# A change to a kernel

A Trainium2 kernel in raw Bass. Each change is traced through the code before it is run; then its result is given, and at the end why.

## The inputs

From the reference program:

~~~python
kernel_name = 'mk_gnn_preln_d4_gnn_r32_31c725'
~~~

The reference program's inputs, by name, type and shape:

~~~text
x: float32 [3125, 64]
src: int32 [100000]
dst: int32 [100000]
edge_attr_4: float32 [100000, 4]
edge_type_8: int32 [100000]
edge_weight1: float32 [100000, 1]
L0_gnn_W: float32 [64, 64]
L0_gnn_a: float32 [128]
L1_gnn_WM: float32 [4, 128, 64]
L1_gnn_bM: float32 [4, 64]
L1_gnn_WU: float32 [4, 1216, 64]
L1_gnn_bU: float32 [4, 64]
L1_gnn_gamma_t: float32 [4, 64]
L1_gnn_beta_t: float32 [4, 64]
L1_gnn_Wmix: float32 [4, 64, 64]
L1_gnn_bmix: float32 [4, 64]
L1_gnn_gamma_o: float32 [4, 64]
L1_gnn_beta_o: float32 [4, 64]
L2_gnn_W1: float32 [8, 64, 64]
L2_gnn_Q1: float32 [8, 64, 4]
L2_gnn_K1: float32 [8, 64, 4]
L2_gnn_b1: float32 [64]
L2_gnn_W2: float32 [8, 64, 64]
L2_gnn_Q2: float32 [8, 64, 4]
L2_gnn_K2: float32 [8, 64, 4]
L2_gnn_b2: float32 [64]
L3_gnn_weight: float32 [8, 64, 64]
L3_gnn_h_bias: float32 [64]
L3_gnn_loop_weight: float32 [64, 64]
~~~

## The kernel

This version passes the check below. Parts that the changes do not touch are left out, as marked.

~~~python
import concourse.bass as bass
from concourse import mybir
from contextlib import ExitStack
f32, i32, bf16 = mybir.dt.float32, mybir.dt.int32, mybir.dt.bfloat16
ALU, ACT, AX = mybir.AluOpType, mybir.ActivationFunctionType, mybir.AxisListType
P = 128
N = 3125
T = 25
NP = P * T
E = 100000
C = 784
BIGB, SMALLB = 28, 14
EP = P * C
F = 64
REL = 8
LAYERS = 4
FULL = N // T
BIG = 1.0e30
G = 4
GROUPS = [range(k, min(k + G, T)) for k in range(0, T, G)]
BIG_GROUPS = [range(k, min(k + 2 * G, T)) for k in range(0, T, 2 * G)]
FIFTH = T // 5
PICK = 3
OWN = SMALLB - PICK
GPICK = 7
RING = 5
NO_EDGE = 1 << 20
ROUND = 12582912.0
class Steps:
    def __init__(self, eng, sem):
        self.eng, self.sem, self.n = eng, sem, 0
    def add(self, ins):
        ins.then_inc(self.sem, 1)
        self.n += 1
        return self.n
    def wait(self, n=None):
        self.eng.wait_ge(self.sem, self.n if n is None else n)
    def do(self, ins):
        self.add(ins)
        self.wait()
    def reset(self):
        if self.n:
            self.wait()
            self.eng.sem_clear(self.sem)
            self.n = 0
class Attention:
    def __init__(self, heads, rels):
        self.H, self.R = heads, rels
        self.D = F // heads
        self.D1 = self.D + 1
        self.A = heads * self.D1
        self.W = self.A + heads
        self.GW = F + heads
        self.QW = rels * heads
GAT, RGAT = Attention(1, 1), Attention(4, REL)
PNA_W = 4 * F
PNA_M = 3 * F
def pairs(b):
    return C // (2 * b)
def gnn(nc, t):
    ctx = ExitStack()
    with ctx:
        def sb(name, shape, dt=f32):
            return ctx.enter_context(nc.sbuf_tensor(name, shape, dt))
        def sem(name):
            return ctx.enter_context(nc.semaphore(name))
        def dram(name, shape, dt=f32):
            return nc.dram_tensor(name, shape, dt).ap()
# ... lines 69 to 78 left out
        X = sb("X", [P, T, F])
        Hn = sb("Hn", [P, T, F])
        Bn = sb("Bn", [P, T, F])
        Y = sb("Y", [P, T, F])
        Z = sb("Z", [P, T, F])
# ... lines 84 to 108 left out
        QN = sb("QN", [P, T, 32])
        tab = sb("tab", [P, 2, REL * (F + 4)])
        XT = sb("XT", [P, 2, 512])
# ... lines 112 to 169 left out
        HQ, HT = BIGB * P, BIGB * T
        oh_q = msgs[:, 0:HQ].bitcast(bf16).rearrange("p (h q j) -> p h q j", h=2, j=BIGB)
        oh_t = msgs[:, HQ:HQ + HT].bitcast(bf16).rearrange("p (h q j) -> p h q j", h=2, j=BIGB)
        at = HQ + HT
        iota_e = msgs[:, at:at + HQ // 2].bitcast(bf16).rearrange("p (q j) -> p q j", j=BIGB)
        at += HQ // 2
        qb = msgs[:, at:at + C // 2].bitcast(bf16)
        tb = msgs[:, at + C // 2:at + C].bitcast(bf16)
        at += C
        gat_rows = msgs[:, at:at + T * GAT.GW].rearrange("p (t w) -> p t w", t=T)
        ZN = C * RGAT.QW // 7
        zeros = rows[:, 0:ZN]
        feats = msgs[:, :].rearrange("p (t w) -> p t w", t=T)
        wT8 = msgs[0:F, 0:REL * F]
        def run_rows(w, b):
            return rows[:, 0:2 * b * w].rearrange("p (h j w) -> p h j w", h=2, j=b)
        def node_rows(w):
            return nodes[:, 0:T * w].rearrange("p (t w) -> p t w", t=T)
        def messages(w, b):
            return msgs[:, 0:2 * b * w].rearrange("p (h j w) -> p h j w", h=2, j=b)
        def dst_scores(qw):
            return qx[:, 0:2 * BIGB * qw].rearrange("p (h j w) -> p h j w", h=2, j=BIGB)
# ... lines 192 to 194 left out
        PAIR = 2 * PICK * P
        near_src = spare[:, T * F:T * F + PAIR].bitcast(i32)
        near = spare[:, T * F + PAIR:T * F + PAIR + PAIR // 2].bitcast(bf16)
        tab_flat = tab[:, :, :].rearrange("p k w -> p (k w)")
        ring = [(qx if k < 3 else tab_flat)[:, k % 3 * PAIR // 2:(k % 3 + 1) * PAIR // 2].bitcast(bf16)
                for k in range(RING)]
        part_hm = Z[:, :, :].rearrange("p t f -> p (t f)").bitcast(bf16).rearrange("p (z t f) -> p z t f", z=2, t=T)
# ... lines 202 to 207 left out
        GEDGES = GPICK * P
        near_src_g = XT[:, :, :].rearrange("p k n -> p (k n)")[:, 0:GEDGES].bitcast(i32)
        near_g = qsel_flat[:, 0:GEDGES // 2].bitcast(bf16)
        nothing_g = qsel_flat[:, GEDGES // 2:GEDGES // 2 + P * 2].bitcast(bf16)[:, 0:GPICK * GAT.GW]
        ring_g = [(qx[:, 2 * BIGB:] if k < 3 else tab_flat)[:, k % 3 * GEDGES // 2:(k % 3 + 1) * GEDGES // 2].bitcast(bf16)
                  for k in range(RING)]
        parts_g = [x[:, :, :].rearrange("p t f -> p (t f)").bitcast(bf16)[:, 0:T * GAT.GW].rearrange(
            "p (t w) -> p t w", t=T) for x in (Bn, Y, Z)]
        psT = [ctx.enter_context(nc.psum_tensor(f"psT{k}", [P, 512], f32)) for k in range(2)]
        psO = [ctx.enter_context(nc.psum_tensor(f"psO{k}", [P, 512], f32)) for k in range(2)]
        psS = [ctx.enter_context(nc.psum_tensor(f"psS{k}", [P, 512], f32)) for k in range(2)]
        psR = ctx.enter_context(nc.psum_tensor("psR", [P, 512], f32))
        psH = ctx.enter_context(nc.psum_tensor("psH", [P, 512], f32))
# ... lines 221 to 273 left out
        rows_in = {k: [sem(f"{k}_rows_in{h}") for h in range(2)] for k in names}
        nodes_in = {k: [sem(f"{k}_nodes_in{g}") for g in range(5 if k == "pna" else 1)] for k in names}
        fix_in = {k: sem(f"{k}_fix_in") for k in names}
        fix_out = {k: sem(f"{k}_fix_out") for k in names}
# ... lines 278 to 283 left out
        def meet(eng, who):
            eng.sem_inc(arrived, 1)
            eng.wait_ge(go[who], 1)
            eng.sem_clear(go[who])
        def meet_sp(sp):
            sp.wait_ge(arrived, 4)
            sp.sem_clear(arrived)
            for s in stage_sems:
                sp.sem_clear(s)
            for s in go.values():
                sp.sem_inc(s, 1)
        def cols(b, h, n):
            return bass.ds((b * 2 + h) * n, n)
        def bc(ap, shape):
            return ap.to_broadcast(shape)
# ... lines 299 to 301 left out
            def load(dst, src, signal=loads_in):
                sp.dma_start(dst, src).then_inc(signal, 16)
# ... lines 304 to 324 left out
            def store_node_tables(table, w, bank_q=None, qw=0):
                tv = table.rearrange("(p t r) w -> p t (r w)", p=P, t=T)
                for s in range(T):
                    sp.wait_ge(evacuated, s + 1)
                    sp.dma_start(tv[:, s, :], tab[:, s % 2, 0:REL * w]).then_inc(tab_stored[s % 2], 16)
                if bank_q is not None:
                    sp.dma_start(bank_q.rearrange("(p t) w -> p t w", p=P), QN[:, :, 0:qw]).then_inc(table_stored, 16)
# ... lines 332 to 397 left out
            def fetch(dst, table, idx, signal, bound):
                pool.indirect_dma_start(dst, None, table, bass.IndirectOffsetOnAxis(ap=idx, axis=0),
                                        bounds_check=bound, oob_is_err=False).then_inc(signal, 16)
            def put(table, src, idx, signal, bound):
                pool.indirect_dma_start(table, bass.IndirectOffsetOnAxis(ap=idx, axis=0), src, None,
                                        bounds_check=bound, oob_is_err=False).then_inc(signal, 16)
            def block_rows(table, idx, rows_of, landed, bound, n, own, b, h):
                nc.gpsimd.tensor_copy(idx_now[:, h, 0:own], idx[:, bass.ds((b * 2 + h) * n, own)]).then_inc(idx_ready, 1)
                pool.wait_ge(idx_ready, b * 2 + h + 1)
                pool.sem_inc(gathering, 1)
                for j in range(own):
                    fetch(rows_of(h, j), table, idx_now[:, h, j:j + 1], landed[h], bound)
            def first_pair(*a):
                for h in range(2):
                    block_rows(*a, 0, h)
            def other_pairs(*a):
                with pool.Fori(1, pairs(a[-2])) as b:
                    for h in range(2):
                        pool.wait_ge(rows_free, b * 2 + h - 1)
                        pool.sem_inc(gathering, 1)
                        block_rows(*a, b, h)
            def fix_and_nodes(w, n, key):
                for h in range(2):
                    pool.wait_ge(runs_stored[h], 16 * pairs(n))
                fetch(fixed[:, 0:w], runs[w], fix_i[:, 0:1], fix_in[key], EP - 1)
                pool.wait_ge(fixed_ready, 1)
                put(runs[w], fixed[:, 0:w], fix_i[:, 0:1], fix_out[key], EP - 1)
                return node_rows(w)
            def fetch_nodes(w, key):
                ns = node_rows(w)
                sems = nodes_in[key]
                for s in range(T):
                    fetch(ns[:, s, :], runs[w], end_i[:, s:s + 1], sems[s * len(sems) // T], EP)
# ... lines 431 to 493 left out
        def _(pe):
            def transposes(src, k, slots):
                if k >= 2:
                    pe.wait_ge(xt_ready, k - 1)
                for i, s in enumerate(slots):
                    last = nc.tensor.transpose(psT[k % 2][0:F, i * P:(i + 1) * P], src[:, s, :], ident[:, :])
                last.then_inc(transposed, 1)
# ... lines 501 to 562 left out
            def total(k):
                pe.wait_ge(sum_ready, k)
                nc.tensor.matmul(psR[:, 0:F], realp[:, :], fa[:, :], start=True, stop=True).then_inc(sum_done, 1)
            def carry_attention(a, k):
                last = run_rows(a.W, BIGB)[:, 1, BIGB - 1, 0:a.A]
                pe.wait_ge(sum_ready, k + 1)
                nc.tensor.transpose(psT[0][0:a.A, 0:P], before_c[:, 0:a.A], ident[:, :])
                nc.tensor.transpose(psT[0][0:a.A, P:2 * P], last, ident[:, :]).then_inc(sum_done, 1)
                pe.wait_ge(sum_ready, k + 2)
                nc.tensor.transpose(psO[0][:, 0:a.A], cD[0:a.A, 0:P], ident[0:a.A, 0:a.A])
                nc.tensor.transpose(psO[0][:, P:P + a.A], cA[0:a.A, 0:P], ident[0:a.A, 0:a.A]).then_inc(sum_done, 1)
# ... lines 574 to 606 left out
            NG = len(GROUPS)
            with pe.Fori(0, LAYERS) as layer:
# ... lines 609 to 612 left out
                last = run_rows(PNA_W, SMALLB)[:, 1, SMALLB - 1, :]
                nc.tensor.transpose(psT[0][:, 0:P], last[:, 0:P], ident[:, :])
                nc.tensor.transpose(psT[1][:, 0:P], last[:, P:2 * P], ident[:, :]).then_inc(sum_done, 1)
                pe.wait_ge(sum_ready, 2)
                nc.tensor.transpose(psO[0][:, 0:P], cA[:, 0:P], ident[:, :])
                nc.tensor.transpose(psO[0][:, P:2 * P], cD[:, 0:P], ident[:, :]).then_inc(sum_done, 1)
                for s in range(T + 1):
                    if s < T:
                        k = NG + s
                        if s % FIFTH == 0:
                            pe.wait_ge(act_done, s // FIFTH + 1)
                        pe.wait_ge(xt_ready, k - 1)
                        for i in range(3):
                            nc.tensor.transpose(psT[k % 2][:, i * P:(i + 1) * P], feats[:, s, i * P:(i + 1) * P], ident[:, :])
                        nc.tensor.transpose(psT[k % 2][0:F, 3 * P:4 * P], Hn[:, s, :], ident[:, :]).then_inc(transposed, 1)
                    if s >= 1:
                        k = NG + s - 1
                        pe.wait_ge(xt_ready, k + 1)
                        pe.wait_ge(evacuated, k - 1)
                        for i in range(3):
                            nc.tensor.matmul(psO[k % 2][:, 0:3 * F], XT[:, k % 2, i * P:(i + 1) * P],
                                             wu[:, i, :, :].rearrange("p g n -> p (g n)"), start=(i == 0), stop=False)
                        nc.tensor.matmul(psO[k % 2][:, 0:F], XT[0:F, k % 2, 3 * P:4 * P], wu0[:, :], start=False,
                                         stop=True).then_inc(product_done, 1)
                total(3)
                total(4)
                pe.wait_ge(operands_ready, 2)
                pair_products(Y, wmix_two, F, NG + T, BIG_GROUPS)
                total(5)
                total(6)
                meet(pe, "pe")
            for k in range(2):
                relation_products(wrel[k])
                carry_attention(RGAT, 0)
                meet(pe, "pe")
            relation_products(wrel[2])
            pe.wait_ge(sum_ready, 1)
            nc.tensor.transpose(psT[0][0:F, 0:P], run_rows(F, SMALLB)[:, 1, SMALLB - 1, :], ident[:, :]).then_inc(sum_done, 1)
            pe.wait_ge(sum_ready, 2)
            nc.tensor.transpose(psO[0][:, 0:F], cD[0:F, 0:P], ident[0:F, 0:F]).then_inc(sum_done, 1)
        @block.scalar
        def _(act):
            asked = [0]
            def func(out, in_, fn, **kw):
                asked[0] += 1
                act.wait_ge(act_asked, asked[0])
                nc.scalar.activation(out, in_, fn, **kw).then_inc(act_done, 1)
            def end():
                asked[0] = 0
                meet(act, "act")
            def group_copies(k0, per_slot=False):
                for g, slots in enumerate(GROUPS):
                    k, n = k0 + g, len(slots) * P
                    act.wait_ge(transposed, k + 1)
                    if k >= 2:
                        act.wait_ge(product_done, G * (g - 1) if per_slot else k - 1)
                    nc.scalar.copy(XT[0:F, k % 2, 0:n], psT[k % 2][0:F, 0:n]).then_inc(xt_ready, 1)
            def pair_copies(k0, groups):
                for g, slots in enumerate(groups):
                    k, n = k0 + g, len(slots) // 2 * P
                    act.wait_ge(transposed, k + 1)
                    if k >= 2:
                        act.wait_ge(product_done, k - 1)
                    if len(slots) % 2:
                        last = nc.scalar.copy(XT[0:F, k % 2, n:n + P], psT[k % 2][0:F, n:n + P])
                    if n:
                        last = nc.scalar.copy(XT[:, k % 2, 0:n], psT[k % 2][:, 0:n])
                    last.then_inc(xt_ready, 1)
            def layer_norm():
                func(s1[:, :], s2[:, :], ACT.Sqrt)
            def load_near(u, src, table):
                act.dma_start(src, t[table][bass.ds(u, 1), :].rearrange("b e -> (b e)").partition_broadcast(P)).then_inc(
                    near_in, 16)
            def next_near(u, out, src, table):
                act.wait_ge(near_in, u * 16 + 16)
                nc.scalar.activation(out, src, ACT.Identity, bias=first_node[:, 0:1]).then_inc(near_ready, 1)
                act.wait_ge(near_ready, u + 1)
                act.sem_inc(gathering, 1)
                load_near(u + 1, src, table)
            def edge_attention(a, picks=False):
                mv = messages(a.A, BIGB)
                near_of = (near_g, near_src_g, "gat_near")
                if picks:
                    act.wait_ge(parts_ready, 1)
                    load_near(0, *near_of[1:])
                    next_near(0, *near_of)
                    act.sem_inc(picked_free, 1)
                with act.Fori(0, pairs(BIGB)) as b:
                    for h in range(2):
                        if picks:
                            u = b * 2 + h
                            act.wait_ge(onehot_ready, u * T + T)
                            next_near(u + 1, *near_of)
                            act.wait_ge(picked_done, u + 1)
                            act.wait_ge(msgs_free, u + 1)
                            nc.scalar.copy(gath[:, h, BIGB - GPICK:, 0:GAT.GW], psH[:, 0:GPICK * GAT.GW].rearrange(
                                "p (j w) -> p j w", j=GPICK)).then_inc(picked_in, 1)
                            act.wait_ge(picked_in, u + 1)
                            act.sem_inc(picked_free, 1)
                        act.wait_ge(scores_ready, b * 2 + h + 1)
                        nc.scalar.activation(decay[:, 0:a.H, :], decay[:, 0:a.H, :], ACT.Exp).then_inc(msgs_ready, 1)
                        nc.scalar.activation(mv[:, h].rearrange("p j (k d) -> p j k d", k=a.H)[:, :, :, a.D],
                                             expo[:, :, 0:a.H], ACT.Exp).then_inc(msgs_ready, 1)
                if picks:
                    act.wait_ge(near_in, 16 * (2 * pairs(BIGB) + 2))
                func(cB[0:a.A, :], cB[0:a.A, :], ACT.Exp)
                func(cC[0:a.A, :], cC[0:a.A, :], ACT.Exp)
                func(fw[:, 0:2, 0:a.H], fw[:, 0:2, 0:a.H], ACT.Exp)
            layer_norm()
            group_copies(0)
            func(s2[:, :], s1[:, :], ACT.Ln)
            edge_attention(GAT, True)
            func(Z[:, :, :], Z[:, :, :], ACT.Exp)
            layer_norm()
            end()
            NG = len(GROUPS)
            with act.Fori(0, LAYERS) as layer:
                pair_copies(0, GROUPS)
                mv = messages(PNA_M, SMALLB)
                def messages_of(rows_, b, h, some):
                    nc.scalar.activation(mv[:, h, some, 0:F], rows_, ACT.Copy, scale=-1.0).then_inc(msgs_ready, 1)
                    nc.scalar.activation(mv[:, h, some, F:2 * F], rows_, ACT.Copy).then_inc(msgs_ready, 1)
                    nc.scalar.activation(mv[:, h, some, 2 * F:], rows_, ACT.Square).then_inc(msgs_ready, 1)
                def gathered_messages(b, h):
                    act.wait_ge(msgs_free, b * 2 + h + 1)
                    act.sem_inc(gathering, 1)
                    now = slice(h * SMALLB, (h + 1) * SMALLB)
                    nc.scalar.activation(cont_now[:, now], cont[:, cols(b, h, SMALLB)], ACT.Copy).then_inc(msgs_ready, 1)
                    nc.scalar.activation(negs_now[:, now], start[:, cols(b, h, SMALLB)], ACT.Copy,
                                         scale=-BIG).then_inc(msgs_ready, 1)
                    act.wait_ge(rows_in["pna"][h], (layer * pairs(SMALLB) + b + 1) * 16 * OWN)
                    messages_of(landing[h], b, h, slice(0, OWN))
                    act.wait_ge(msgs_ready, (b * 2 + h) * 8 + 5 + 3 * h)
                    act.sem_inc(rows_free, 1)
                def picked_messages(b, h):
                    messages_of(picked[:, h].rearrange("p (j f) -> p j f", j=PICK), b, h, slice(OWN, SMALLB))
                def pair_messages(b, more):
                    gathered_messages(b, 0)
                    if more:
                        act.wait_ge(onehot_ready, b * T + T)
                        next_near(b + 1, *near_of)
                    act.wait_ge(picked_done, b + 1)
                    picked_messages(b, 0)
                    act.wait_ge(msgs_free, b * 2 + 2)
                    picked_messages(b, 1)
                    act.wait_ge(msgs_ready, b * 16 + 11)
                    act.sem_inc(picked_free, 1)
                    gathered_messages(b, 1)
                near_of = (near, near_src, "pna_near")
                load_near(0, *near_of[1:])
                next_near(0, *near_of)
                act.sem_inc(picked_free, 1)
                last = pairs(SMALLB) - 1
                with act.Fori(0, last) as b:
                    pair_messages(b, True)
                pair_messages(last, False)
                act.wait_ge(near_in, 16 * (last + 2))
                for s in range(T + 1):
                    if s < T:
                        k = NG + s
                        if s % FIFTH == 0:
                            some = slice(s, s + FIFTH)
                            func(feats[:, some, 3 * F:4 * F], feats[:, some, 4 * F:5 * F], ACT.Sqrt, bias=tiny[:, 0:1])
                        act.wait_ge(transposed, k + 1)
                        act.wait_ge(product_done, k - 1)
                        nc.scalar.copy(XT[:, k % 2, 0:3 * P], psT[k % 2][:, 0:3 * P])
                        nc.scalar.copy(XT[0:F, k % 2, 3 * P:], psT[k % 2][0:F, 3 * P:]).then_inc(xt_ready, 1)
                    if s >= 1:
                        act.wait_ge(product_done, NG + s)
                        nc.scalar.copy(Y[:, s - 1, :], psO[(NG + s - 1) % 2][:, 0:F]).then_inc(base_ready, 1)
                func(fb[:, :], fc[:, :], ACT.Sqrt)
                pair_copies(NG + T, BIG_GROUPS)
                func(fb[:, :], fc[:, :], ACT.Sqrt)
                end()
            for k in range(2):
                if k == 0:
                    layer_norm()
                group_copies(0, per_slot=True)
                edge_attention(RGAT)
                if k:
                    layer_norm()
                end()
            group_copies(0, per_slot=True)
        @block.vector
        def _(dve):
            st = Steps(dve, dve_steps)
            V = nc.vector
            asked, sums = [0], [0]
            def tt(out, a, b, op):
                st.do(V.tensor_tensor(out, a, b, op))
            def ts(out, a, x, op, y=None, op1=None):
                if y is None:
                    st.do(V.tensor_scalar(out, a, x, None, op))
                else:
                    st.do(V.tensor_scalar(out, a, x, y, op, op1))
            def copy(out, a):
                st.do(V.tensor_copy(out, a))
            def ask(wait=True):
                asked[0] += 1
                dve.sem_inc(act_asked, 1)
                if wait:
                    dve.wait_ge(act_done, asked[0])
            def ask_pe(wait=True):
                sums[0] += 1
                dve.sem_inc(sum_ready, 1)
                if wait:
                    dve.wait_ge(sum_done, sums[0])
            def end():
                st.reset()
                asked[0] = sums[0] = 0
                meet(dve, "dve")
            def over_t(x, w=F):
                return bc(x.unsqueeze(2), [P, x.shape[1], w])
            def over_f(x):
                return bc(x.unsqueeze(1), [P, T, F])
            def layer_norm():
                st.do(V.tensor_reduce(s3[:, :], X[:, :, :], AX.X, ALU.add))
                ts(s3[:, :], s3[:, :], 1.0 / F, ALU.mult)
                tt(Hn[:, :, :], X[:, :, :], over_t(s3[:, :]), ALU.subtract)
                tt(Z[:, :, :], Hn[:, :, :], Hn[:, :, :], ALU.mult)
                st.do(V.tensor_reduce(s2[:, :], Z[:, :, :], AX.X, ALU.add))
                ts(s2[:, :], s2[:, :], 1.0 / F, ALU.mult, 1e-5, ALU.add)
                ask()
                st.do(V.reciprocal(s3[:, :], s1[:, :]))
                tt(Hn[:, :, :], Hn[:, :, :], over_t(s3[:, :]), ALU.mult)
                ts(Hn[:, :, :], Hn[:, :, :], 0.0, ALU.max)
            def batch_norm(buf, squares, gamma, beta):
                def sum_of(of):
                    st.do(V.tensor_reduce(fa[:, :], of.rearrange("p t f -> p f t"), AX.X, ALU.add))
                    ask_pe()
                sum_of(buf)
                ts(fb[:, :], psR[:, 0:F], 1.0 / N, ALU.mult)
                tt(buf, buf, over_f(fb[:, :]), ALU.subtract)
                tt(squares, buf, buf, ALU.mult)
                sum_of(squares)
                ts(fc[:, :], psR[:, 0:F], 1.0 / N, ALU.mult, 1e-5, ALU.add)
                ask()
                st.do(V.reciprocal(fb[:, :], fb[:, :]))
                tt(fb[:, :], fb[:, :], gamma, ALU.mult)
                tt(buf, buf, over_f(fb[:, :]), ALU.mult)
                tt(buf, buf, over_f(beta), ALU.add)
            def block_masks(b, h, n, extra=None):
                st.add(V.tensor_copy(cont_now[:, 0:n], cont[:, cols(b, h, n)]))
                st.add(V.tensor_scalar(negs_now[:, 0:n], start[:, cols(b, h, n)], -BIG, None, ALU.mult))
                if extra is not None:
                    st.add(V.tensor_copy(extra_now[:, 0:n], extra[:, cols(b, h, n)]))
                st.wait()
            def finish_block(h):
                st.wait()
                dve.sem_inc(block_done[h], 1)
                st.reset()
            def one_hot(hots, of, u, s):
                dve.wait_ge(onehot_used, u * T + s + 1)
                V.tensor_scalar(hots[s % RING], of, float(s), None, ALU.is_equal).then_inc(onehot_ready, 1)
            def split(of, table, rest):
                copy(of[0], table)
                tt(rest, table, of[0], ALU.subtract)
                copy(of[1], rest)
                tt(rest, rest, of[1], ALU.subtract)
                copy(of[2], rest)
            def scan(out, data0, data1, initial, op0, op1):
                return V.tensor_tensor_scan(out, data0, data1, initial, op0, op1)
            def evacuate(k0, n, take, groups=GROUPS):
                for g, slots in enumerate(groups):
                    k = k0 + g
                    dve.wait_ge(product_done, k + 1)
                    take(slice(slots[0], slots[-1] + 1), psO[k % 2][:, 0:len(slots) * n].rearrange(
                        "p (s n) -> p s n", n=n))
                    st.wait()
                    dve.sem_inc(evacuated, 1)
            def edge_attention(a, key, picks=0):
                n = BIGB
                landed = rows_in[key]
                rv, mv, qv = run_rows(a.W, n), messages(a.A, n), dst_scores(a.QW)
                st.do(V.memset(rv[:, 1, n - 1, :], 0.0))
                st.do(V.memset(maxrun[:, :, :], -BIG))
                if picks:
                    dve.wait_ge(near_ready, 1)
                    for s in range(T):
                        one_hot(ring_g, near_g, 0, s)
                dve.wait_ge(q_first_in[key], 16)
                st.reset()
                def attend(b, h, hots=False):
                    u = b * 2 + h + 1
                    block_masks(b, h, n, etyf if a.R > 1 else None)
                    dve.wait_ge(spread_in[h], b * 16 + 16)
                    for c in range(a.QW):
                        st.add(scan(qv[:, h, :, c], cont_now[:, :], qv[:, h, :, c], qlast[:, c:c + 1], ALU.mult, ALU.add))
                    st.wait()
                    if a.R == 1:
                        q = qv[:, h]
                    else:
                        tt(onehot[:, :, :], bc(iota_f[:, 0:REL].unsqueeze(1), [P, n, REL]),
                           bc(extra_now[:, :].unsqueeze(2), [P, n, REL]), ALU.is_equal)
                        tt(qsel[:, :, :, :], qv[:, h].rearrange("p j (k r) -> p j k r", k=a.H),
                           bc(onehot[:, :, :].unsqueeze(2), [P, n, a.H, REL]), ALU.mult)
                        st.do(V.tensor_reduce(expo[:, :, :], qsel[:, :, :, :], AX.X, ALU.add))
                        q = expo[:, :, 0:a.H]
                    copy(qlast[:, 0:a.QW], qv[:, h, n - 1, :])
                    if hots:
                        dve.wait_ge(near_ready, u + 1)
                        for s in range(3):
                            one_hot(ring_g, near_g, u, s)
                    dve.wait_ge(landed[h], (b + 1) * 16 * (n - picks))
                    dve.sem_inc(gathering, 1)
                    if picks:
                        dve.wait_ge(picked_in, u)
                    tt(score[:, :, 0:a.H], q, gath[:, h, :, F:F + a.H], ALU.add)
                    st.do(V.scalar_tensor_tensor(score[:, :, 0:a.H], score[:, :, 0:a.H], 0.2, score[:, :, 0:a.H],
                                                 ALU.mult, ALU.max))
                    for k in range(a.H):
                        st.add(scan(maxrun[:, k, 1:], negs_now[:, :], score[:, :, k], maxrun[:, k, 0:1],
                                    ALU.add, ALU.max))
                    st.wait()
                    st.add(V.tensor_tensor(expo[:, :, 0:a.H], score[:, :, 0:a.H],
                                           maxrun[:, 0:a.H, 1:].rearrange("p k j -> p j k"), ALU.subtract))
                    tt(decay[:, 0:a.H, :], maxrun[:, 0:a.H, 0:n], maxrun[:, 0:a.H, 1:], ALU.subtract)
                    ts(decay[:, 0:a.H, :], decay[:, 0:a.H, :], 0.0, ALU.min)
                    dve.sem_inc(scores_ready, 1)
                    dve.wait_ge(runs_free[h], b + 1)
                    st.add(V.tensor_copy(rv[:, h, :, a.A:], maxrun[:, 0:a.H, 1:].rearrange("p k j -> p j k")))
                    copy(maxrun[:, 0:a.H, 0:1], maxrun[:, 0:a.H, n:])
# ... lines 935 to 943 left out
                    if a.H == 1:
                        for j in range(n):
                            before = rv[:, h, j - 1, :] if j else rv[:, 1 - h, n - 1, :]
                            st.add(V.scalar_tensor_tensor(rv[:, h, j, 0:a.A], before[:, 0:a.A], decay[:, 0, j:j + 1],
                                                          mv[:, h, j, :], ALU.mult, ALU.add))
                            if hots and 3 + j < T:
                                one_hot(ring_g, near_g, u, 3 + j)
                            st.wait()
                    else:
                        for c in range(a.A):
                            st.add(scan(rv[:, h, :, c], decay[:, c // a.D1, :], mv[:, h, :, c],
# ... lines 955 to 1013 left out
            def take_gat(sl, ps):
                st.add(V.tensor_copy(gat_rows[:, sl, :], ps[:, :, 0:GAT.GW]))
                st.add(V.tensor_copy(s4[:, sl], ps[:, :, GAT.GW]))
# ... lines 1017 to 1031 left out
            def floor_of(x, step):
                ts(x, x, 0.5, ALU.add, 1.0 / step, ALU.mult)
                ts(x, x, -0.5, ALU.add)
                ts(x, x, ROUND, ALU.add)
                ts(x, x, -ROUND, ALU.add)
# ... lines 1037 to 1072 left out
            st.do(V.scalar_tensor_tensor(s2[:, :], hasnot[:, :], float(EP), s2[:, :], ALU.mult, ALU.add))
            copy(end_i[:, :], s2[:, :])
            dve.sem_inc(starts_ready, 1)
            st.do(V.tensor_reduce(col1[:, :], start[:, :], AX.X, ALU.max))
            ts(col1[:, :], col1[:, :], -1.0, ALU.mult, 1.0, ALU.add)
            copy(cB[:, :], bc(col1[:, :], [P, P]))
            dve.sem_inc(sum_ready, 1)
            dve.wait_ge(sum_done, 5)
            copy(contT[:, :], psS[1][:, 0:P])
            ts(negT[:, :], contT[:, :], -1.0, ALU.add, BIG, ALU.mult)
            ts(s3[:, :], deg[:, :], 1.0, ALU.max)
            st.do(V.reciprocal(rden[:, :], s3[:, :]))
            ts(s1[:, :], deg[:, :], 1.0, ALU.add)
            ask()
            ts(amp[:, :], s2[:, :], 1.0 / 2.5, ALU.mult)
            tt(s3[:, :], hasnot[:, :], s2[:, :], ALU.add)
            st.do(V.reciprocal(s3[:, :], s3[:, :]))
            ts(s3[:, :], s3[:, :], 2.5, ALU.mult)
            tt(att[:, :], s3[:, :], has[:, :], ALU.mult)
            dve.wait_ge(end0_in, 16)
            copy(col1[:, :], end0_i[:, :])
            copy(col2[:, :], col1[:, :])
            floor_of(col2[:, :], C)
            copy(col3[:, :], part_i[:, :])
            tt(col2[:, :], col2[:, :], col3[:, :], ALU.is_equal)
            tt(col2[:, :], col2[:, :], cont[:, 0:1], ALU.mult)
            ts(col3[:, :], col2[:, :], -float(NO_EDGE), ALU.mult, float(NO_EDGE), ALU.add)
            tt(col3[:, :], col3[:, :], col1[:, :], ALU.add)
            copy(fix_i[:, :], col3[:, :])
            copy(first_node[:, :], part_i[:, :])
            ts(first_node[:, :], first_node[:, :], -float(T), ALU.mult)
            st.do(V.memset(nothing_g, 0.0))
            split(parts_g, gat_rows, nodes[:, 6 * C:6 * C + T * GAT.GW].rearrange("p (t w) -> p t w", t=T))
            dve.sem_inc(parts_ready, 1)
            dve.sem_inc(onehot_used, RING)
            dve.sem_inc(msgs_free, 2)
            dve.wait_ge(weights_in, 16 * (2 * LAYERS + 1 + 8 + 3))
            sums[0] = 5
            for k in range(2):
                ask_pe()
                copy(wT8, psR[0:F, :])
                ask_pe()
                small = psS[0][0:F, 0:8 * REL].rearrange("f (r w) -> f r w", r=REL)
                st.add(V.tensor_copy(wrel[k][:, REL * F:REL * F + 32].rearrange("f (r w) -> f r w", r=REL),
                                     small[:, :, 0:4]))
                copy(wrel[k][:, REL * F + 32:].rearrange("f (k r) -> f k r", r=REL),
                     small[:, :, 4:8].rearrange("f r k -> f k r"))
            dve.wait_ge(zero_filled, 16 * 7)
            edge_attention(GAT, "gat", GPICK)
            ts(Y[:, :, :], Z[:, :, :], 0.0, ALU.max)
            ts(Z[:, :, :], Z[:, :, :], 0.0, ALU.min)
            ask()
            st.do(V.scalar_tensor_tensor(Y[:, :, :], Z[:, :, :], -1.0, Y[:, :, :], ALU.add, ALU.add))
            tt(X[:, :, :], X[:, :, :], Y[:, :, :], ALU.add)
            layer_norm()
            end()
            NG = len(GROUPS)
            with dve.Fori(0, LAYERS) as layer:
                st.add(V.tensor_copy(bm_now[:, :], bm[:, bass.ds(layer * F, F)]))
                st.do(V.memset(wm_two, 0.0))
                for h in range(2):
                    half = slice(h * F, (h + 1) * F)
                    copy(wm_two[half, 2 * F * h:2 * F * (h + 1)].rearrange("f (k n) -> f k n", k=2),
                         wm[half, bass.ds(layer, 1), :, :].rearrange("f l k n -> f (l k) n"))
                dve.sem_inc(operands_ready, 1)
                def take_pna(sl, ps):
                    n = sl.stop - sl.start
                    st.add(V.tensor_copy(Y[:, sl, :], ps[:, :, 0:F]))
                    tt(Bn[:, sl, :], ps[:, :, F:2 * F], bc(bm_now[:, :].unsqueeze(1), [P, n, F]), ALU.add)
                evacuate(0, 2 * F, take_pna)
                dve.sem_inc(table_ready, 1)
                st.do(V.memset(nothing, 0.0))
                split(parts, Y[:, :, :], nodes[:, 0:T * F].rearrange("p (t f) -> p t f", t=T))
                dve.sem_inc(parts_ready, 1)
                dve.sem_inc(onehot_used, RING)
                dve.sem_inc(msgs_free, 2)
                dve.wait_ge(near_ready, 1)
                for s in range(T):
                    one_hot(ring, near, 0, s)
                tt(Bn[:, :, :], Bn[:, :, :], over_t(has[:, :]), ALU.mult)
                tt(Bd[:, :, :], Bn[:, :, :], over_t(deg[:, :]), ALU.mult)
                n = SMALLB
                rv, mv = run_rows(PNA_W, n), messages(PNA_M, n)
                st.do(V.memset(rv[:, 1, n - 1, 0:2 * F], -BIG))
                st.do(V.memset(rv[:, 1, n - 1, 2 * F:], 0.0))
                st.reset()
                def block_pair(b, one_hots):
                    if one_hots:
                        dve.wait_ge(near_ready, b + 2)
                    s = 0
                    for h in range(2):
                        dve.wait_ge(msgs_ready, (b * 2 + h) * 8 + 8)
                        dve.sem_inc(gathering, 1)
                        dve.wait_ge(runs_free[h], b + 1)
                        for j in range(n):
                            before = rv[:, h, j - 1, :] if j else rv[:, 1 - h, n - 1, :]
                            if j:
                                st.wait(st.n - 1)
                            st.add(V.scalar_tensor_tensor(rv[:, h, j, 0:2 * F], before[:, 0:2 * F],
                                                          negs_now[:, h * n + j:h * n + j + 1], mv[:, h, j, 0:2 * F], ALU.add, ALU.max))
                            if j:
                                st.wait(st.n - 1)
                            st.add(V.scalar_tensor_tensor(rv[:, h, j, 2 * F:], before[:, 2 * F:],
                                                          cont_now[:, h * n + j:h * n + j + 1], mv[:, h, j, F:], ALU.mult, ALU.add))
                            for _ in range((2 if j < 5 and not h else 1) if one_hots and s < T else 0):
                                one_hot(ring, near, b + 1, s)
                                s += 1
                        finish_block(h)
                        dve.sem_inc(msgs_free, 1)
                with dve.Fori(0, pairs(n) - 1) as b:
                    block_pair(b, True)
                block_pair(pairs(n) - 1, False)
                st.add(V.memset(cA[:, 0:1], -BIG))
                st.do(V.memset(cD[:, 0:1], 0.0))
                ask_pe()
                st.add(scan(cA[:, 1:], negT[:, :], psT[0][:, 0:P], -BIG, ALU.add, ALU.max))
                st.do(scan(cD[:, 1:], contT[:, :], psT[1][:, 0:P], 0.0, ALU.mult, ALU.add))
                ask_pe()
                dve.wait_ge(fix_in["pna"], layer * 16 + 16)
                st.add(V.tensor_tensor(fixed[:, 0:2 * F], psO[0][:, 0:P], fixed[:, 0:2 * F], ALU.max))
                tt(fixed[:, 2 * F:], psO[0][:, P:2 * P], fixed[:, 2 * F:], ALU.add)
                dve.sem_inc(fixed_ready, 1)
                dve.wait_ge(loads_in, 16 * 12)
                ts(par[:, 0, :], par[:, 0, :], 1.0 / float(N) ** 0.5, ALU.mult)
                st.do(V.memset(wmix_two, 0.0))
                for h in range(2):
                    half = slice(h * F, (h + 1) * F)
                    copy(wmix_two[half, half], wmix[half, :])
                def aggregates(g, part):
                    sl = slice(g * FIFTH, (g + 1) * FIFTH)
                    nmax, amax, asum, asq = (node_rows(PNA_W)[:, sl, k * F:(k + 1) * F] for k in range(4))
                    mean, mx, mn, _, var, s_ = (feats[:, sl, k * F:(k + 1) * F] for k in range(6))
                    if part == 0:
                        dve.wait_ge(nodes_in["pna"][g], (layer + 1) * 16 * FIFTH)
                        st.add(V.tensor_tensor(Z[:, sl, :], asum, over_t(rden[:, sl]), ALU.mult))
                        st.add(V.tensor_tensor(var, asq, over_t(rden[:, sl]), ALU.mult))
                    elif part == 1:
                        st.wait()
                        tt(Z[:, sl, :], Z[:, sl, :], Z[:, sl, :], ALU.mult)
                        st.add(V.tensor_tensor(s_, asum, Bd[:, sl, :], ALU.add))
                    elif part == 2:
                        st.add(V.tensor_tensor(var, var, Z[:, sl, :], ALU.subtract))
                        st.add(V.tensor_tensor(mx, amax, Bn[:, sl, :], ALU.add))
                    else:
                        st.wait()
                        st.add(V.tensor_scalar(var, var, 0.0, None, ALU.max))
                        st.add(V.tensor_tensor(mn, Bn[:, sl, :], nmax, ALU.subtract))
                        tt(mean, s_, over_t(rden[:, sl]), ALU.mult)
                        ask(False)
                for part in range(4):
                    aggregates(0, part)
                for g in range(5):
                    for s in range(g * FIFTH, (g + 1) * FIFTH):
                        ps = psO[(NG + s) % 2]
                        dve.wait_ge(base_ready, s + 1)
                        st.do(V.scalar_tensor_tensor(Y[:, s, :], ps[:, F:2 * F], amp[:, s:s + 1], Y[:, s, :],
                                                     ALU.mult, ALU.add))
                        st.do(V.scalar_tensor_tensor(Y[:, s, :], ps[:, 2 * F:3 * F], att[:, s:s + 1], Y[:, s, :],
                                                     ALU.mult, ALU.add))
                        dve.sem_inc(evacuated, 1)
                        if g < 4 and s % FIFTH < 4:
                            aggregates(g + 1, s % FIFTH)
                    sl = slice(g * FIFTH, (g + 1) * FIFTH)
                    st.add(V.scalar_tensor_tensor(Y[:, sl, :], Y[:, sl, :], 1.0 / float(N) ** 0.5,
                                                  bc(par[:, 0, :].unsqueeze(1), [P, FIFTH, F]), ALU.mult, ALU.add))
                st.wait()
                batch_norm(Y[:, :, :], Z[:, :, :], par[:, 1, :], par[:, 2, :])
                dve.sem_inc(operands_ready, 1)
                def take_mix(sl, ps):
                    tt(Bn[:, sl, :], ps, bc(par[:, 3, :].unsqueeze(1), [P, sl.stop - sl.start, F]), ALU.add)
                    st.do(V.scalar_tensor_tensor(Bn[:, sl, :], Bn[:, sl, :], 0.01, Bn[:, sl, :], ALU.mult, ALU.max))
                    st.add(V.tensor_tensor(Z[:, sl, :], Bn[:, sl, :], Hn[:, sl, :], ALU.add))
                evacuate(NG + T, F, take_mix, BIG_GROUPS)
                batch_norm(Z[:, :, :], Y[:, :, :], par[:, 4, :], par[:, 5, :])
                st.do(V.scalar_tensor_tensor(Hn[:, :, :], Z[:, :, :], 0.0, Hn[:, :, :], ALU.max, ALU.add))
                end()
            def evacuate_relations(w, take):
                for s in range(T):
                    tv = tab[:, s % 2, 0:REL * w].rearrange("p (r w) -> p r w", r=REL)
                    dve.wait_ge(product_done, s + 1)
                    if s >= 2:
                        dve.wait_ge(tab_stored[s % 2], 16 * (s // 2))
                    take(s, tv, psO[s % 2][:, :].rearrange("p (r w) -> p r w", r=REL), psS[s % 2])
                    st.wait()
                    dve.sem_inc(evacuated, 1)
            def take_rgat(s, tv, ps, small):
                st.add(V.tensor_copy(tv[:, :, 0:F], ps))
                st.add(V.tensor_copy(tv[:, :, F:], small[:, 0:32].rearrange("p (r w) -> p r w", r=REL)))
                st.add(V.tensor_copy(QN[:, s, :], small[:, 32:64]))
            for k in range(2):
                if k == 0:
                    tt(X[:, :, :], X[:, :, :], Hn[:, :, :], ALU.add)
                    layer_norm()
                dve.sem_inc(operands_ready, 1)
                evacuate_relations(RGAT.GW, take_rgat)
                edge_attention(RGAT, f"rgat{k}")
                tt(Z[:, :, :], Z[:, :, :], over_f(brow[:, k, :]), ALU.add)
                if k == 0:
                    ts(Hn[:, :, :], Z[:, :, :], 0.0, ALU.max)
                else:
                    tt(X[:, :, :], X[:, :, :], Z[:, :, :], ALU.add)
                    layer_norm()
                end()
            def take_rgcn(s, tv, ps, small):
                st.add(V.tensor_tensor(tv, ps, bc(brow[:, 2, :].unsqueeze(1), [P, REL, F]), ALU.add))
                st.add(V.tensor_copy(Bn[:, s, :], small[:, 0:F]))
            dve.sem_inc(operands_ready, 1)
            evacuate_relations(F, take_rgcn)
            n = SMALLB
            rv, mv = run_rows(F, n), messages(F, n)
            st.do(V.memset(rv[:, 1, n - 1, :], 0.0))
            st.reset()
            with dve.Fori(0, pairs(n)) as b:
                for h in range(2):
                    block_masks(b, h, n, wgt)
                    dve.wait_ge(rows_in["rgcn"][h], (b + 1) * 16 * n)
                    tt(mv[:, h], gath[:, h, 0:n, 0:F], bc(extra_now[:, 0:n].unsqueeze(2), [P, n, F]), ALU.mult)
                    dve.sem_inc(rows_free, 1)
                    dve.wait_ge(runs_free[h], b + 1)
                    for j in range(n):
                        before = rv[:, h, j - 1, :] if j else rv[:, 1 - h, n - 1, :]
                        st.do(V.scalar_tensor_tensor(rv[:, h, j, :], before, cont_now[:, j:j + 1], mv[:, h, j, :],
                                                     ALU.mult, ALU.add))
                    finish_block(h)
            st.do(V.memset(cD[:, 0:1], 0.0))
            ask_pe()
            st.do(scan(cD[0:F, 1:], contT[0:F, :], psT[0][0:F, 0:P], 0.0, ALU.mult, ALU.add))
            ask_pe()
            dve.wait_ge(fix_in["rgcn"], 16)
            tt(fixed[:, 0:F], psO[0][:, 0:F], fixed[:, 0:F], ALU.add)
            dve.sem_inc(fixed_ready, 1)
            dve.wait_ge(nodes_in["rgcn"][0], 16 * T)
            tt(Z[:, :, :], node_rows(F), Bn[:, :, :], ALU.add)
            tt(X[:, :, :], X[:, :, :], Z[:, :, :], ALU.add)
            dve.sem_inc(result_ready, 1)
_WEIGHTS = ("L0_gnn_W", "L0_gnn_a", "L1_gnn_WM", "L1_gnn_bM", "L1_gnn_WU", "L1_gnn_bU", "L1_gnn_gamma_t",
            "L1_gnn_beta_t", "L1_gnn_Wmix", "L1_gnn_bmix", "L1_gnn_gamma_o", "L1_gnn_beta_o", "L2_gnn_W1",
            "L2_gnn_Q1", "L2_gnn_K1", "L2_gnn_b1", "L2_gnn_W2", "L2_gnn_Q2", "L2_gnn_K2", "L2_gnn_b2",
            "L3_gnn_weight", "L3_gnn_h_bias", "L3_gnn_loop_weight")
def kernel(**inputs):
    import numpy as np
    import concourse.bacc as bacc
    from concourse import mybir as mb
    from concourse.bass_utils import run_bass_kernel_spmd
    def padded(a, n, fill=0):
        a = np.asarray(a)
        return np.concatenate([a, np.full((n - a.shape[0],) + a.shape[1:], fill, a.dtype)])
    def near_sources(n, pick):
        a = arrays["src"].reshape(P, C // n, n)[:, :, n - pick:]
        return padded(np.ascontiguousarray(a.transpose(1, 2, 0)).reshape(2 * pairs(BIGB), -1), 2 * pairs(BIGB) + 2)
    arrays = {
        "x": padded(inputs["x"], NP),
        "src": padded(inputs["src"], EP).reshape(P, C),
        "dst": np.concatenate([np.full((1,), -1, np.int32), padded(inputs["dst"], EP, N)]),
        "edge_type_8": padded(inputs["edge_type_8"], EP).reshape(P, C),
        "edge_weight1": padded(inputs["edge_weight1"], EP).reshape(P, C),
    }
    arrays["pna_near"] = near_sources(SMALLB, PICK)
    arrays["gat_near"] = near_sources(BIGB, GPICK)
    for name in _WEIGHTS:
        arrays[name] = np.ascontiguousarray(inputs[name])
    nc = bacc.Bacc("TRN2", target_bir_lowering=False, num_devices=1)
    t = {k: nc.dram_tensor(f"in_{k}", a.shape, mb.dt.from_np(a.dtype), kind="ExternalInput").ap()
         for k, a in arrays.items()}
    t["out"] = nc.dram_tensor("out_x", (NP, F), mb.dt.float32, kind="ExternalOutput").ap()
    gnn(nc, t)
    r = run_bass_kernel_spmd(nc, [{f"in_{k}": a for k, a in arrays.items()}], core_ids=[0])
    return r.results[0]["out_x"][0:N]
~~~

## The check

Each version is built for the chip and then run in the instruction-level simulator with its race detector on. The run must end, and the outputs must be finite and agree with the reference within bounds. A version can fail by a data race, a semaphore race, a deadlock, NaN or inf, wrong values, a read of memory that it has not written, or a refusal by the build. The simulator fills memory that was never written with NaN and refuses most reads of bytes that still belong to an earlier tile.

## Change 1, to the kernel above

~~~diff
--- before.py
+++ after.py
@@ -770,8 +770,9 @@
                 for s in range(T + 1):
                     if s < T:
                         k = NG + s
-                        if s % FIFTH == 0:
-                            some = slice(s, s + FIFTH)
+                        if s == 0 or (s % FIFTH == FIFTH - 2 and s + 2 < T):
+                            at = s + 2 if s else 0
+                            some = slice(at, at + FIFTH)
                             func(feats[:, some, 3 * F:4 * F], feats[:, some, 4 * F:5 * F], ACT.Sqrt, bias=tiny[:, 0:1])
                         act.wait_ge(transposed, k + 1)
                         act.wait_ge(product_done, k - 1)
@@ -1230,8 +1231,11 @@
                         st.do(V.scalar_tensor_tensor(Y[:, s, :], ps[:, 2 * F:3 * F], att[:, s:s + 1], Y[:, s, :],
                                                      ALU.mult, ALU.add))
                         dve.sem_inc(evacuated, 1)
-                        if g < 4 and s % FIFTH < 4:
-                            aggregates(g + 1, s % FIFTH)
+                        if s < 2:
+                            aggregates(1, 2 * s)
+                            aggregates(1, 2 * s + 1)
+                        elif 4 <= s < 16:
+                            aggregates(s // 4 + 1, s % 4)
                     sl = slice(g * FIFTH, (g + 1) * FIFTH)
                     st.add(V.scalar_tensor_tensor(Y[:, sl, :], Y[:, sl, :], 1.0 / float(N) ** 0.5,
                                                   bc(par[:, 0, :].unsqueeze(1), [P, FIFTH, F]), ALU.mult, ALU.add))
~~~

### Trace

1. Hunk 1 (ScalarE, PNA slot loop): the Sqrt `func` of a fifth moves from s = 0, 5, 10, 15, 20 to an earlier slot; it touches `feats` columns 4F:5F (read) and 3F:4F (written), `act_asked`, `act_done`.
Hunk 2 (VectorE, same phase): the `aggregates` parts of fifths 1 to 4 move to earlier slots; they touch `Z`, `feats`, `nodes_in["pna"][g]`, `dve_steps`, `act_asked`.

2. ScalarE schedule, T = 25, FIFTH = 5. The test `s % FIFTH == FIFTH - 2` holds at s = 3, 8, 13, 18, 23; `s + 2 < T` drops 23. With s = 0: `at` = 0, 5, 10, 15, 20. Five calls, slices 0:5 to 20:25, as before. `asked` reaches 5, so the later `func(fb...)` calls stay numbers 6 and 7. The name `at` is local to the engine function and used only there.

3. VectorE schedule. s = 0: fifth 1 parts 0, 1. s = 1: fifth 1 parts 2, 3. `s // 4 + 1`, `s % 4`: s = 4..7 gives fifth 2, 8..11 fifth 3, 12..15 fifth 4, parts 0..3 in order. Each fifth is covered once. `ask(False)` runs before the loop (ask 1) and after s = 1, 7, 11, 15 (asks 2 to 5). Totals match step 2.

4. Can the earlier ScalarE waits close a cycle? VectorE slot s needs `dve.wait_ge(base_ready, s + 1)`, which ScalarE gives at the end of its trip s + 1 (`copy(Y[:, s - 1, :]...)`).
Ask 2: awaited at trip 3, given after VectorE slot 1, which needs trip 2. Ask 3: trip 8, slot 7 needs base_ready 8, given at the end of trip 8. This is the tight case: trip s raises base_ready to s, so trip 8 raises it to 8, and slot 7 waits for `base_ready >= 8`.

5. That case in full. In ScalarE trip 8 the order is: `func` with `act.wait_ge(act_asked, asked[0])` at 3, then the `XT` copies, then `act.wait_ge(product_done, NG + s)` and `nc.scalar.copy(Y[:, s - 1, :], ...).then_inc(base_ready, 1)` for slot 7. Trips 1 to 7 have raised base_ready to 7. The ScalarE sequencer stops at the wait for `act_asked >= 3`, ahead of the copy that would make 8.
VectorE: slots 4, 5, 6 need base_ready 5, 6, 7 and run parts 0, 1, 2 of fifth 2. Slot 7 opens with `dve.wait_ge(base_ready, 8)`; `aggregates(2, 3)`, holding `ask(False)`, comes after it.

6. Is there another source of either count? `act_asked` is raised in the printed code only in `ask`. Within a layer no `ask` precedes `aggregates(0, 3)`; `end()` resets `asked`, and `pe.wait_ge(act_done, s // FIFTH + 1)` shows the counts restart at each meet. So `act_asked` stands at 2. The list `stage_sems` is left out; ScalarE's restart of `asked[0] = 0` at `end()` implies the clear. `base_ready` has one printed increment, the `Y` copy. ScalarE waits for ask 3, VectorE waits for base_ready 8, and each increment stands behind the other's wait. The cycle forms on every schedule in layer 0.

7. Check against the passing code: there fifth 2's ask came after slot 8 (needs trip 9) and was awaited at trip 10. The rule, with the wait ahead of the `Y` copy in its trip, is ask slot + 1 < waiting trip. New pairs: (1, 3) holds, (7, 8) fails, (11, 13) holds, (15, 18) holds. Only fifth 2 breaks it.

8. Is a race met before the stall? Slot 0 runs parts 0, 1: part 0 waits on `nodes_in["pna"][1]`, part 1 begins with `st.wait()`. Slot 1, part 2 reads `var` (part 0) and `Z` (the `tt` of part 1), both already waited for. Part 3 begins with `st.wait()`, covering `s_`, `var`, `mx`; its closing `tt` waits for all steps before `ask`. Slots 4 to 6 have `st.do` between the parts. The end-of-fifth `st.add` on `Y[:, 0:5]` follows part 0 of fifth 2 and shares no bytes with it.

9. Cross-engine before the stall. Fifth 1's Sqrt at trip 3 reads `var` after ask 2 and writes slots 5:10 columns 3F:4F; TensorE then transposes slots below 5 and reads slot 5 only after `act_done >= 2`. Fifth 2 writes `feats` slots 10:15 and `Z`, which TensorE does not read until `act_done >= 3`. `act_asked` is raised only by VectorE's `sem_inc` and `act_done` only by ScalarE's activations, so no wait can be met by a different increment. No operand, shape or allocation changes.

10. Weighing: totals balance, the moved accesses stay ordered by `st.wait()` and `ask`, and the build has nothing new to refuse. The cycle of steps 5 and 6 is certain: ScalarE at trip 8 on `act_asked >= 3`, VectorE at slot 7 on `base_ready >= 8`, TensorE stopping behind them. The run is expected to hang in the first PNA layer.

Verdict before the run: it deadlocks (chance of passing: 2 in 100).

### Result

The version deadlocked.

~~~text
DeadlockException: Deadlock detected!
simulate(): machine quiescent with 8 timeline(s) still parked — deadlock:
  Core 0: ACT waits for DVE, DVE waits for ACT.
  The program has branches, so an instruction said to be still to come may never run.
  Core 0: ACT is stuck at I-5428 (Activation, kernel.py:659): act_asked (Sem133) is 2 and must be >= 3. DVE I-7371 (EventSemaphore, just before kernel.py:1229) adds 1 on each pass of its loop, and DVE is stuck in that loop at I-7440; 14 more instructions would add to it.
  Core 0: DVE is stuck at I-7440 (TensorScalarPtr, kernel.py:1229): base_ready (Sem109) is 7 and must be >= 8. ACT I-5388 (TensorCopy, kernel.py:783) adds 1 on each pass of its loop, and ACT is stuck in that loop at I-5428; 24 more instructions would add to it.
  Core 0: SP is stuck at I-300 (ISA, kernel.py:290): arrived (Sem186) is 1 and must be >= 4. PL I-1547 (EventSemaphore, just before kernel.py:287) adds 1 on each pass of its loop, and PL is stuck in that loop at I-1549; 11 more instructions would add to it.
  Core 0: PE is stuck at I-4504 (EventSemaphore, just before kernel.py:633): xt_ready (Sem106) is 15 and must be >= 16. ACT I-5210 (TensorCopy, kernel.py:679) adds 1 on each pass of its loop, and ACT is stuck in that loop at I-5428; 56 more instructions would add to it.
  Core 0: PL is stuck at I-1549 (ISA, kernel.py:287): go_pool (Sem190) is 0 and must be >= 1. SP I-350 (EventSemaphore, just before kernel.py:329) would add 1, but comes 50 instructions after I-300, where SP is 
~~~

## Trying a fix

Steps 4 and 5 found this fault: ACT at trip 8 holds with act_asked 2, needing 3, while DVE at slot 7 holds with base_ready 7, needing 8. Step 7's margin requires fifth 2's ask by slot 6; starting its parts at slot 3 keeps the Sqrt at trip 8.

~~~diff
--- before.py
+++ after.py
@@ -1235,6 +1235,6 @@
                             aggregates(1, 2 * s)
                             aggregates(1, 2 * s + 1)
-                        elif 4 <= s < 16:
-                            aggregates(s // 4 + 1, s % 4)
+                        elif 3 <= s < 15:
+                            aggregates((s + 1) // 4 + 1, (s + 1) % 4)
                     sl = slice(g * FIFTH, (g + 1) * FIFTH)
                     st.add(V.scalar_tensor_tensor(Y[:, sl, :], Y[:, sl, :], 1.0 / float(N) ** 0.5,
~~~

Fifths 2, 3 and 4 now ask after slots 6, 10 and 14, which need ScalarE trips 7, 11 and 15; the waits stand at trips 8, 13 and 18. Each part still runs once, and five asks remain. The new interleavings at slots 4, 9 and 14 put different parts before the Y update, but their bytes are disjoint and st.wait() keeps dependent parts ordered. The remaining risk is a fault hidden behind the first stall. Chance of passing: 94 in 100.

The patched version passed the check.

The run confirms that the patched version finishes with right values in the simulator; it was not run on a chip. The patch cures the fault: the asks now pair with their trips as (1, 3), (6, 8), (10, 13), (14, 18). It gives up no part of the change and keeps every early Sqrt. Fifths 3 and 4 also move a slot earlier, although their pairs already held; no run tested that shift alone.

## Why change 1 failed

An ask given in VectorE slot x can be awaited ahead of the `Y` copy, as the Sqrt's is, only in a ScalarE trip above x + 1, because slot x needs the `Y` copy at the end of trip x + 1. The original kernel paired (3, 5), (8, 10), (13, 15), (18, 20). A chip would hang too (not run): neither wait can be met on any schedule, and the Trainium skill, "Debugging Trainium Hangs", lists unsatisfiable semaphore waits as a cause of hangs.

The trace in hindsight. Steps 5 and 7 decided it: the order inside trip 8, and the pair (7, 8) as the one that fails. Step 1 overstates the moves: the Sqrt at s = 0 and part 0 of fifth 1 stay in their slots, as steps 2 and 3 list them. Step 2 is wrong in one side remark: the name `at` is also used in `gnn` (`at = HQ + HT`), though the assignment in the engine function is local and leaves that one untouched. Step 6 rested on left-out lines: it inferred the clearing of `act_asked` without the list `stage_sems`, and counted only printed increments. The message settles the counts at the stall as traced. Steps 8 and 9 found no race before the stall; the patched version moves the parts of fifths 2 to 4 one slot earlier, so its pass supports those steps for fifth 1 and only indirectly for the slots that changed.

To carry over. When a raw Bass change moves a wait in one engine's loop or its increment in another engine's loop, pair each increment with its wait for every trip, and check that no wait standing before the increment depends, directly or through other engines, on an instruction behind the wait that the increment must meet.
